# A change to a kernel

A Trainium2 kernel in raw Bass. Each change is traced through the code before it is run; then its result is given, and at the end why.

## The inputs

From the reference program:

~~~python
kernel_name = 'mk_adaln_d4_jaxref_r8_b0dc43'
~~~

The reference program's inputs, by name, type and shape:

~~~text
L0_attn_x: float32 [16, 256, 128]
L0_attn_w_qkv: float32 [128, 384]
L0_attn_w_out: float32 [128, 128]
L0_attn_bandha_gate: float32 [16, 8]
L0_ffn_gate_w: float32 [64, 128]
L0_ffn_gate_bias: float32 [64]
L0_ffn_w_gate: float32 [64, 128, 64]
L0_ffn_w_up: float32 [64, 128, 64]
L0_ffn_w_down: float32 [64, 64, 128]
L0_c: float32 [16, 128]
L0_wmod: float32 [128, 768]
L1_attn_Wq: float32 [128, 256]
L1_attn_Wk: float32 [128, 256]
L1_attn_Wv: float32 [128, 256]
L1_attn_Wo: float32 [256, 128]
L1_attn_lambda_q1: float32 [16, 8]
L1_attn_lambda_k1: float32 [16, 8]
L1_attn_lambda_q2: float32 [16, 8]
L1_attn_lambda_k2: float32 [16, 8]
L1_attn_rms_scale: float32 [16]
L1_ffn_Wfc_s: float32 [128, 512]
L1_ffn_bfc_s: float32 [512]
L1_ffn_Wproj_s: float32 [512, 128]
L1_ffn_bproj_s: float32 [128]
L1_ffn_Wr: float32 [128, 8]
L1_ffn_Wfc: float32 [8, 128, 512]
L1_ffn_bfc: float32 [8, 512]
L1_ffn_Wproj: float32 [8, 512, 128]
L1_ffn_bproj: float32 [8, 128]
L1_c: float32 [16, 128]
L1_wmod: float32 [128, 768]
L2_attn_Wq: float32 [128, 128]
L2_attn_bq: float32 [128]
L2_attn_Wk: float32 [8, 128]
L2_attn_Wv: float32 [8, 128]
L2_attn_bv: float32 [8]
L2_attn_Wo: float32 [128, 128]
L2_attn_bo: float32 [128]
L2_ffn_g1: float32 [128]
L2_ffn_g2: float32 [128]
L2_ffn_wq: float32 [128, 128]
L2_ffn_wk: float32 [128, 32]
L2_ffn_wv: float32 [128, 32]
L2_ffn_wo: float32 [128, 128]
L2_ffn_gate: float32 [128, 4]
L2_ffn_w1: float32 [4, 128, 384]
L2_ffn_w2: float32 [4, 384, 128]
L2_ffn_w3: float32 [4, 128, 384]
L2_c: float32 [16, 128]
L2_wmod: float32 [128, 768]
L3_attn_ln1_w: float32 [128]
L3_attn_ln1_b: float32 [128]
L3_attn_wq: float32 [128, 128]
L3_attn_bq: float32 [128]
L3_attn_wk: float32 [128, 128]
L3_attn_bk: float32 [128]
L3_attn_wv: float32 [128, 128]
L3_attn_bv: float32 [128]
L3_attn_wo: float32 [128, 128]
L3_attn_bo: float32 [128]
L3_attn_ln2_w: float32 [128]
L3_attn_ln2_b: float32 [128]
L3_attn_fc_w: float32 [128, 512]
L3_attn_fc_b: float32 [512]
L3_attn_proj_w: float32 [512, 128]
L3_attn_proj_b: float32 [128]
L3_ffn_w_router: float32 [8, 128]
L3_ffn_w1: float32 [8, 128, 176]
L3_ffn_w2: float32 [8, 176, 128]
L3_ffn_w3: float32 [8, 128, 176]
L3_c: float32 [16, 128]
L3_wmod: float32 [128, 768]
~~~

## The kernel

This version passes the check below. Parts that the changes do not touch are left out, as marked.

~~~python
from contextlib import ExitStack
import numpy as np
import concourse.bass as bass
from concourse import mybir
P = 128
F32 = mybir.dt.float32
BF16 = mybir.dt.bfloat16
ALU = mybir.AluOpType
ACT = mybir.ActivationFunctionType
AX = mybir.AxisListType.X
NB, T, D = 16, 256, 128
NTOK = NB * T
HD = 8
NEG = -1.0e30
# ... lines 15 to 18 left out
C_ID, C_MEAN, C_TRI, C_COS, C_SIN = 0, 128, 256, 384, 640
# ... lines 20 to 37 left out
    up, lo = np.array([2.0 ** 36, 2.0 ** -17, 0.0]), np.array([0.0, -2.0 ** -16, -2.0 ** 37])
    k[MAX0 - 32:MAX0 - 30] = 1.0
    for tile, row in ((0, 50 - 32), (1, 57 - 32)):
        for n in range(4):
            q[row + n, tile], k[row + n, tile] = i // 27 == n, -2.0 ** 64 * (i // 27 > n)
    row = FREE - 32
# ... lines 44 to 48 left out
def bits16(a):
    u = np.ascontiguousarray(a, np.float32).view(np.uint32)
    u = ((u + 0x7FFF + ((u >> 16) & 1)) >> 16).astype(np.uint16)
    return np.ascontiguousarray(u).view(np.float32)
class Chip:
    def __init__(self, nc, ctx, ins):
        self.nc, self.ctx, self.ins = nc, ctx, ins
        self.sems, self.free = {}, []
        self.XT = self.sb("XT", [P, NTOK])
        self.HT = self.sb("HT", [P, NTOK])
        self.CST = self.sb("CST", [P, C_END])
        self.MOD = self.sb("MOD", [P, 4, 6, NB])
# ... lines 61 to 63 left out
        self.bank = [ctx.enter_context(nc.psum_tensor(f"bank{i}", [P, 512], F32)) for i in range(8)]
        self.ID = self.CST[:, C_ID:C_ID + P]
        self.MEAN = self.CST[:, C_MEAN:C_MEAN + P]
    def sb(self, name, shape, dt=F32, ctx=None):
        return (ctx or self.ctx).enter_context(self.nc.sbuf_tensor(name, shape, dt))
    def sem(self, name):
        if name not in self.sems:
            self.sems[name] = self.ctx.enter_context(self.nc.semaphore(name))
        return self.sems[name]
def start_phase(c, x_in):
    nc, b = c.nc, c.bank
    G = 4
# ... lines 76 to 80 left out
        SG = c.sb("SGm", [P, 4, 2, NB], ctx=ctx)
# ... lines 82 to 86 left out
        x_turned, x_copied = c.sem("x_turned"), c.sem("x_copied")
        xv = x_in.rearrange("b (g p) d -> p (b g) d", p=P)
        block = ctx.enter_context(nc.Block())
        @block.sync
        def _(sp):
            sp.dma_start(c.CST[:, :], c.ins["consts"]).then_inc(const_in, 16)
            for g in range(NG):
                sp.dma_start(XS[:, g, :, :], xv[:, g * G:(g + 1) * G, :]).then_inc(x_landed[g], 16)
        @block.scalar
        def _(act):
            for l in range(4):
                act.dma_start(CT[:, l, :], c.ins[f"cT{l}"]).then_inc(mod_in, 16)
                act.dma_start(WM[:, l, :], c.ins[f"wmod{l}"]).then_inc(mod_in, 16)
            act.wait_ge(mod_in, 16 * 8)
            nc.scalar.activation(SC[:, :, :], CT[:, :, :], ACT.Silu).then_inc(silu_ready, 1)
        @block.gpsimd
        def _(pool):
            nc.gpsimd.memset(c.HALF[:, :], -0.5).then_inc(const_ready, 1)
            nc.gpsimd.memset(c.ONES[:, :], 1.0).then_inc(const_ready, 1)
        @block.tensor
        def _(pe):
            pe.wait_ge(const_in, 16)
            for g in range(NG):
                pe.wait_ge(x_landed[g], 16)
                if g >= 2:
                    pe.wait_ge(x_copied, g - 1)
                for k in range(G):
                    m = pe.transpose(b[g % 2][:, k * P:(k + 1) * P], XS[:, g, k, :], c.ID)
                m.then_inc(x_turned, 1)
            pe.wait_ge(silu_ready, 1)
            for l in range(4):
                for j in range(6):
                    m = pe.matmul(b[2][:, (l * 6 + j) * NB:(l * 6 + j + 1) * NB],
                                  WM[:, l, j * D:(j + 1) * D], SC[:, l, :], start=True, stop=True)
            m.then_inc(mod_mm, 1)
# ... lines 122 to 143 left out
    G = 4
# ... lines 145 to 149 left out
        block = ctx.enter_context(nc.Block())
        @block.tensor
        def _(pe):
            for g in range(NG):
                if g >= 2:
                    pe.wait_ge(o_copied, g - 1)
                for k in range(G):
                    t = g * G + k
                    m = pe.transpose(b[g % 2][:, k * P:(k + 1) * P], c.XT[:, t * P:(t + 1) * P], c.ID)
                m.then_inc(o_turned, 1)
        @block.vector
        def _(v):
            for g in range(NG):
                v.wait_ge(o_turned, g + 1)
                v.tensor_copy(XS[:, g, :, :].rearrange("p k d -> p (k d)"), b[g % 2][:, :]).then_inc(o_copied, 1)
        @block.sync
        def _(sp):
            for g in range(NG):
                sp.wait_ge(o_copied, g + 1)
                sp.dma_start(ov[:, g * G:(g + 1) * G, :], XS[:, g, :, :]).then_inc(o_out, 16)
            sp.wait_ge(o_out, 16 * NG)
class Signal:
    def __init__(self, sem):
        self.sem, self.base, self.per = sem, 0, 1
    def value(self, b, k=None):
        return b * self.per + (self.base + (self.per if k is None else k))
def after(eng, signal, b, k=None):
    value = signal.value(b, k)
    if not isinstance(value, int) or value > 0:
        eng.wait_ge(signal.sem, value)
def signals(c, **per):
    found = []
    for name, n in per.items():
        s = c.free.pop() if c.free else Signal(c.sem(name))
        s.per = n
        found.append(s)
    return found
def close(c, found, n=NB):
    for s in found:
        s.base += n * s.per
    c.free.extend(reversed(found))
def attention_phase(c, cfg):
    nc, bank = c.nc, c.bank
# ... lines 193 to 206 left out
    R2 = cfg["CW"] // P
# ... lines 208 to 216 left out
    with ExitStack() as ctx:
        sb = lambda name, shape, dt=F32: c.sb(cfg["name"] + name, shape, dt, ctx)
# ... lines 219 to 224 left out
        VE, RS, DG = sb("VE", [P, 2]), sb("RS", [P, 2]), sb("DG", [P, 2, P])
# ... lines 226 to 230 left out
        M2 = sb("M2", [HG, 2, 2, T], BF16)
# ... lines 232 to 246 left out
            HM, OH, SG, SGM, GATE = sb("HM", [P, P]), sb("OH", [P, T]), sb("SG", [P, 1]), sb("SGM", [P, P]), sb("GATE", [P, T])
        if diff:
            CX2 = sb("CX2", [P, 2, 4, VW])
            LQ = sb("LQ", [P, 4, 16, HD])
            LS, LE, NLAM = sb("LS", [P, 2, 16]), sb("LE", [P, 2, 16]), sb("NLAM", [P, 16])
            CSQ = sb("CSQ", [P, 2, 16, VW])
            CM, CR = sb("CM", [P, 2, 16]), sb("CR", [P, 2, 16])
        w_in, zeroed, vx_ones, sg_ready, sgm_ready, gate_mm, gate_ready, ls_ready, le_ready, lam_ready = (
            c.sem(cfg["name"][0:2] + n) if n in ("w_in", "zeroed", "vx_ones") else c.sem(n)
            for n in ("w_in", "zeroed", "vx_ones", "sg_ready", "sgm_ready", "gate_mm", "gate_ready",
                      "ls_ready", "le_ready", "lam_ready"))
        rows_in, rows_ready = c.sem(cfg["name"][0:2] + "rows_in"), c.sem(cfg["name"][0:2] + "rows_ready")
        S = signals(c, mean_ready=int(centered), xc_ready=int(centered), sq_ready=1, var_ready=1, ve_ready=1, rs_ready=1, dg_ready=1, bc_ready=1,
                    xn_ready=1, h_ready=1, qk_ready=QK, qk_copied=QK, half_ready=int(bool(rope)), rope_ready=int(bool(rope)),
                    hi_ready=R, res_ready=R, mid_ready=R, lo_ready=R, parts_sent=16 * 14, parts_sent_1=16 * 12 * (R - 1),
                    v_ready=1, v_copied=1, s_ready=NH, s_used=NH, nmq_ready=4 * int(causal), mt_ready=2, mhi_ready=2, mlo_ready=2, m_sent_0=16 * 2, m_sent_1=16 * 2,
                    st_ready=NH, p_ready=NH, pv_done=NU, ct_ready=NS, t_ready=NS, rc_ready=NS, cx_ready=NS,
                    dif_ready=2 * NS * DF, csq_ready=DF, cm_ready=2 * DF, cr_ready=DF, cxn_ready=DF,
# ... lines 265 to 290 left out
        tok = lambda b: slice(b * T, (b + 1) * T) if isinstance(b, int) else bass.ds(b * T, T)
        one = lambda b: slice(b, b + 1) if isinstance(b, int) else bass.ds(b, 1)
# ... lines 293 to 326 left out
        block = ctx.enter_context(nc.Block())
# ... lines 328 to 766 left out
def tok(b, n=T):
    return slice(b * n, (b + 1) * n) if isinstance(b, int) else bass.ds(b * n, n)
def one(b):
    return slice(b, b + 1) if isinstance(b, int) else bass.ds(b, 1)
def norm_phase(c, cfg, NT, LG=None, prefetch=()):
    nc, bank, SRC, centered = c.nc, c.bank, cfg["nsrc"], cfg["ncentered"]
    E = cfg.get("E", 0) if LG is not None else 0
    with ExitStack() as ctx:
        sb = lambda name, shape, dt=F32: c.sb(cfg["name"] + "n" + name, shape, dt, ctx)
        XC, SQ, XN = sb("XC", [P, 4, T]), sb("SQ", [P, 2, T]), sb("XN", [P, T])
        H = sb("H", [P, 4, T])
        VE, RS, DG = sb("VE", [P, 2, 2]), sb("RS", [P, 2, 2]), sb("DG", [P, 2, 2, P])
        COL, WR = sb("COL", [P, 2]), sb("WR", [P, max(E, 1)])
        S = signals(c, n_mean=int(centered), n_xc=int(centered), n_sq=1, n_var=1, n_ve=1, n_rs=1, n_dg=1, n_bc=1, n_xn=1,
                    n_h=1, n_copied=1, n_logits=int(E > 0), n_lg=int(E > 0))
        mean, xc, sq, var, ve, rs, dg, bc, xn, hr, copied, logits, lg = S
        w_in = c.sem(cfg["name"] + "n_w_in")
# ... lines 784 to 794 left out
        block = ctx.enter_context(nc.Block())
        @block.sync
        def _(sp):
            for dst, src in loads:
                sp.dma_start(dst, c.ins[src]).then_inc(w_in, 16)
            for dst, src, sem in prefetch:
                sp.dma_start(dst, c.ins[src]).then_inc(sem, 16)
# ... lines 802 to 833 left out
        def _(pool):
            def step(t, m):
                if has(-1, t):
                    d = (m - 1) % 2
                    after(pool, ve, t - 1)
                    after(pool, dg, t - 3)
                    nc.gpsimd.tensor_tensor(RS[:, d, :], VE[:, d, :], c.HALF[:, 0:2], ALU.pow).then_inc(rs.sem, 1)
            steps(pool, step)
        @block.scalar
        def _(act):
            def step(t, m):
                if has(0, t):
                    if centered:
                        after(act, xc, t)
                    after(act, var, t - 2)
                    nc.scalar.activation(SQ[:, m % 2, :], XC[:, m, :] if centered else SRC[:, tok(t)], ACT.Square).then_inc(sq.sem, 1)
                if has(-4, t):
                    after(act, hr, t - 4)
                    nc.scalar.copy(NT[:, tok(t - 4)], H[:, m % 4, :]).then_inc(copied.sem, 1)
            steps(act, step)
# ... lines 854 to 898 left out
NT_TILES = NTOK // P
def combine_phase(c, cfg, LG, CB3, CBF):
    nc, bank, E, name = c.nc, c.bank, cfg["E"], cfg["name"]
    N = NT_TILES
    G = 8
    with ExitStack() as ctx:
        sb = lambda nm, shape, dt=F32: c.sb(name + "c" + nm, shape, dt, ctx)
        PB, W = sb("PB", [P, N, E]), sb("W", [P, N, E])
        R1, R2, R3, R4 = (sb(f"R{k}", [P, N]) for k in range(4))
        GG = G if E == 64 else E
        KEY = sb("KEY", [P, N, GG])
        RK, SELG, CMP = sb("RK", [P, N, GG]), sb("SELG", [P, N, GG]), sb("CMP", [P, N, GG, GG])
        EP = min(E, 32)
# ... lines 912 to 915 left out
            SFC, BIAS, M8 = sb("SFC", [P, N, E]), sb("BIAS", [P, E]), sb("M8", [P, N, 8])
            T1, SEL = sb("T1", [P, N, E]), sb("SEL", [P, N, E])
            M1, M2, CNT, GB = (sb(nm, [P, N, 8]) for nm in ("M1", "M2", "CNT", "GB"))
            RUN = sb("RUN", [P, N, E])
        r_in, r_act, r_step, r_run, r_pos, r_val, r_t, r_hi, r_res, r_mid, r_lo, r_z, r_tm = (
            c.sem("r_" + nm) for nm in ("in", "act", "step", "run", "pos", "val", "t", "hi", "res", "mid", "lo", "z", "tm"))
        base = c.counts
        b0 = dict(base)
        block = ctx.enter_context(nc.Block())
        bc3 = lambda a, n: a.unsqueeze(2).to_broadcast([P, N, n])
        loads = [(BIAS[:, :], "rbias")] if E == 64 else []
        @block.sync
        def _(sp):
            for dst, src in loads:
                sp.dma_start(dst, c.ins[src]).then_inc(r_in, 16)
        @block.gpsimd
        def _(pool):
            nc.gpsimd.memset(CB3[:, :, :], 0.0).then_inc(r_z, 1)
# ... lines 934 to 978 left out
        def _(v):
            count = [b0["step"]]
            def then(ins):
                count[0] += 1
                ins.then_inc(r_step, 1)
                v.wait_ge(r_step, count[0])
# ... lines 985 to 994 left out
            if E == 64:
                v.wait_ge(r_act, b0["act"] + 1)
                g4 = lambda a: a.rearrange("p n (g k) -> p (n g) k", g=8)
                gb = lambda a: a.rearrange("p n g -> p (n g)").unsqueeze(2).to_broadcast([P, N * 8, 8])
                sfc = g4(SFC[:, :, :])
# ... lines 1000 to 1034 left out
                    last = v.scalar_tensor_tensor(w, bank[q][:, :], cfg["CAP"] - 0.5, w, ALU.is_lt, ALU.mult)
# ... lines 1036 to 1069 left out
def experts_phase(c, cfg, NT, W1, W3, W2, CB3, CBF, w_in, nw):
    nc, bank, name = c.nc, c.bank, cfg["name"]
    NCH, sel, glu, fn = cfg["NCH"], cfg["sel"], cfg["glu"], cfg["fn"]
    F = 512
    NI = NTOK // F
    new = [s is not None and (m == 0 or sel[m - 1] != s) for m, s in enumerate(sel)]
    NBC = sum(new)
    kth = [sum(new[:m + 1]) - 1 for m in range(NCH)]
    gated = [s is not None for s in sel]
    NGT = sum(gated)
# ... lines 1080 to 1083 left out
    with ExitStack() as ctx:
        sb = lambda nm, shape, dt=F32: c.sb(name + "e" + nm, shape, dt, ctx)
        SG, HS, T1 = sb("SG", [P, 2, F]), sb("HS", [P, 4, F]), sb("T1", [P, F])
# ... lines 1087 to 1094 left out
        S = signals(c, e_g=NCH, e_u=NCH * int(glu), e_act=NCH, e_bc=NBC, e_t1=NCH * int(glu), e_hs=NGT, e_dn=NCH,
# ... lines 1096 to 1108 left out
        block = ctx.enter_context(nc.Block())
        @block.sync
        def _(sp):
            for dst, src in small:
                sp.dma_start(dst, c.ins[src]).then_inc(s_in, 16)
        @block.gpsimd
        def _(pool):
            if NBC:
                nc.gpsimd.dma_start(SELB[:, :, :].rearrange("p k x -> p (k x)"), c.ins[cfg["selector"]]).then_inc(sel_in, 16)
        @block.tensor
        def _(pe):
# ... lines 1120 to 1123 left out
            def up(i, j, m):
# ... lines 1125 to 1140 left out
            def down(i, j, m):
                if gated[m]:
                    after(pe, hs_ready, i, gi[m] + 1)
                else:
                    after(pe, act_done, i, m + 1)
                if m == 0:
                    after(pe, y_used, i - 2)
                mm = pe.matmul(bank[6 + j][:, :], W2[:, m, :], HS[:, m % 4, :], start=(m == 0), stop=(m == NCH - 1 and CBF is None))
                mm.then_inc(dn_done.sem, 1)
                if m == NCH - 1 and CBF is not None:
                    pe.matmul(bank[6 + j][:, :], BPJ[:, :], CBF[:, tok(i, F)], start=False, stop=True).then_inc(y_ready.sem, 1)
# ... lines 1152 to 1162 left out
        def _(act):
            act.wait_ge(s_in, 16 * len(small))
            def step(i, j):
                for m in range(NCH):
                    q = (j * NCH + m) % 2
                    after(act, g_ready, i, m + 1)
                    if glu:
                        after(act, t1_ready, i, m - 1)
                    elif gated[m]:
                        after(act, hs_ready, i - 1 if m == 0 else i, gi[(m - 1) % NCH])
                    if not gated[m]:
                        slot_used(act, i, m)
                    dst = HS[:, m % 4, :] if not gated[m] else SG[:, q, :]
                    nc.scalar.activation(dst, bank[q][:, :], fn, bias=FB[:, m:m + 1] if cfg.get("hbias") else 0.0)\
                        .then_inc(act_done.sem, 1)
            steps(act, step)
        @block.vector
        def _(v):
# ... lines 1181 to 1217 left out
def linear_attention_phase(c, NT):
    nc, bank = c.nc, c.bank
    N = NT_TILES
    with ExitStack() as ctx:
        sb = lambda nm, shape, dt=F32: c.sb("l" + nm, shape, dt, ctx)
        WQKV, BIAS, WO, BO = sb("WQKV", [P, 384]), sb("BIAS", [1, 384]), sb("WO", [P, P]), sb("BO", [P, 1])
        X, V, RL, EX, FQK = sb("X", [P, 2, P]), sb("V", [P, 2, P]), sb("RL", [P, 256]), sb("EX", [P, 256]), sb("F", [P, 2, 256])
        M1, M2 = sb("M1", [P, 2, 8, 8, 16]), sb("M2", [P, 16, 8, 8])
        KV, KS, NUM, DQ = sb("KV", [P, 8, 8]), sb("KS", [P, 8]), sb("NUM", [P, 16, 8]), sb("DQ", [P, 16, 8])
        DN, RD, AT, ATT = sb("DN", [P, 16]), sb("RD", [P, 16]), sb("AT", [P, 2, P]), sb("ATT", [P, P])
        w_in = c.sem("l_w_in")
        S = signals(c, l_x=1, l_p=1, l_v=1, l_rl=1, l_ex=1, l_f=1, l_m1=1, l_kv=1, l_ks=1, l_m2=1, l_num=1,
                    l_dq=1, l_dn=2, l_rd=1, l_at=1, l_t=1, l_att=1, l_o=1, l_y=1)
        xr, pr, vr, rl, ex, fr, m1, kv, ks, m2, num, dq, dn, rd, at, tr, att, orr, yr = S
# ... lines 1232 to 1241 left out
        block = ctx.enter_context(nc.Block())
        @block.sync
        def _(sp):
            for dst, src in loads:
                sp.dma_start(dst, c.ins[src]).then_inc(w_in, 16)
        @block.scalar
        def _(act):
            def step(t, p):
                if has(1, t):
# ... lines 1251 to 1256 left out
                    nc.scalar.copy(V[:, 1 - p, :], bank[1 - p][:, 256:384]).then_inc(vr.sem, 1)
                if has(-1, t):
                    after(act, tr, t - 1)
                    after(act, orr, t - 2)
                    nc.scalar.copy(ATT[:, :], bank[2][:, 0:P]).then_inc(att.sem, 1)
                if has(2, t):
                    b, j = t + 2, p
                    after(act, pr, b - 2)
                    nc.scalar.copy(X[:, j, :], NT[:, tok(b, P)]).then_inc(xr.sem, 1)
            steps(act, step)
        @block.tensor
        def _(pe):
            pe.wait_ge(w_in, 16 * len(loads))
            def step(t, p):
                if has(-1, t):
# ... lines 1272 to 1274 left out
                    pe.transpose(bank[2][:, 0:P], AT[:, j, :], c.ID).then_inc(tr.sem, 1)
# ... lines 1276 to 1286 left out
        def _(pool):
            def step(t, p):
                if has(1, t):
                    b, j = t + 1, 1 - p
                    fk = FQK[:, j, P:2 * P].rearrange("p (h d) -> p d h", d=8).unsqueeze(2).to_broadcast([P, 8, 8, 16])
                    vv = V[:, j, :].rearrange("p (h e) -> p e h", e=8).unsqueeze(1).to_broadcast([P, 8, 8, 16])
                    after(pool, vr, b)
                    after(pool, fr, b)
                    after(pool, kv, b - 2)
                    nc.gpsimd.tensor_tensor(M1[:, j, :, :, :], fk, vv, ALU.mult).then_inc(m1.sem, 1)
            steps(pool, step)
        @block.vector
        def _(v):
            v.wait_ge(w_in, 16 * len(loads))
            def step(t, p):
                if has(1, t):
# ... lines 1303 to 1306 left out
                    v.scalar_tensor_tensor(FQK[:, j, :], EX[:, :], 1.0, RL[:, :], ALU.min, ALU.add).then_inc(fr.sem, 1)
                if has(0, t):
                    after(v, m1, t)
                    after(v, m2, t - 1)
                    v.tensor_reduce(KV[:, :, :], M1[:, p, :, :, :], AX, ALU.add).then_inc(kv.sem, 1)
                    after(v, dq, t - 1)
                    v.tensor_reduce(KS[:, :], FQK[:, p, P:2 * P].rearrange("p (h d) -> p d h", d=8), AX, ALU.add).then_inc(ks.sem, 1)
                if has(0, t):
# ... lines 1315 to 1317 left out
                    v.tensor_tensor(DQ[:, :, :], FQK[:, p, 0:P].rearrange("p (h d) -> p h d", d=8),
                                    KS[:, :].unsqueeze(1).to_broadcast([P, 16, 8]), ALU.mult).then_inc(dq.sem, 1)
                    after(v, kv, t)
                    after(v, num, t - 1)
                    v.tensor_tensor(M2[:, :, :, :], fq, kve, ALU.mult).then_inc(m2.sem, 1)
                    after(v, dq, t)
                    v.tensor_reduce(DN[:, :], DQ[:, :, :], AX, ALU.add).then_inc(dn.sem, 1)
                    after(v, m2, t)
                    v.tensor_reduce(NUM[:, :, :], M2[:, :, :, :], AX, ALU.add).then_inc(num.sem, 1)
                    after(v, dn, t, 1)
                    v.tensor_scalar(DN[:, :], DN[:, :], 1e-6, None, ALU.add).then_inc(dn.sem, 1)
                    after(v, dn, t)
                    v.reciprocal(RD[:, :], DN[:, :]).then_inc(rd.sem, 1)
# ... lines 1331 to 1335 left out
                if has(0, t):
# ... lines 1337 to 1339 left out
                    v.tensor_tensor(AT[:, p, :].rearrange("p (h e) -> p h e", h=16), NUM[:, :, :],
                                    RD[:, :].unsqueeze(2).to_broadcast([P, 16, 8]), ALU.mult).then_inc(at.sem, 1)
            steps(v, step)
    close(c, S, N)
def ffn(c, cfg):
    with ExitStack() as ctx:
        sb = lambda nm, shape, dt=F32: c.sb(cfg["name"] + nm, shape, dt, ctx)
        NCH, E = cfg["NCH"], cfg.get("E")
        NT = sb("NT", [P, NTOK])
        W1, W2 = sb("W1", [P, NCH * P]), sb("W2", [P, NCH, P])
        W3 = sb("W3", [P, NCH * P]) if cfg["glu"] else None
        w_in = c.sem(cfg["name"] + "w_in")
        loads = [(W1[:, :], cfg["w1"], w_in), (W2[:, :, :].rearrange("p m d -> p (m d)"), cfg["w2"], w_in)]
        if cfg["glu"]:
            loads.append((W3[:, :], cfg["w3"], w_in))
        CB3 = sb("CB3", [P, 2 if E == 64 else 1, NTOK], BF16) if E else None
        CBF = sb("CBF", [8, NTOK]) if cfg.get("ebias") else None
        with ExitStack() as inner:
            LG = c.sb(cfg["name"] + "LG", [P, NT_TILES, E], F32, inner) if E else None
            norm_phase(c, cfg, NT, LG, loads)
# ... lines 1360 to 1365 stand in the diff
        c = Chip(nc, ctx, ins)
        nc.disable_value_cache = True
        start_phase(c, ins["x"])
        ln = dict(centered=True, eps=1e-5)
        xnorm = dict(nsrc=c.XT, ncentered=True, neps=1e-5)
        hnorm = dict(nsrc=c.HT, ncentered=True, neps=1e-5)
# ... lines 1372 to 1379 stand in the diff
                    sel=[m // 4 for m in range(32)] + [None] * 4, glu=False, fn=ACT.Gelu_apprx_tanh,
                    w1="w1_1", w2="w2_1", selector="sel1", hbias="hb1", ybias="yb1", ebias="eb1"))
        attention_phase(c, dict(ln, name="a2", score_slots=8, layer=2, NH=16, HK=1, HV=1, VW=8, CW=128, causal=False,
                                bq="bq2", bv="bv2", bo="bo2", wq="wq2", wk="wk2", wv="wv2", wo="wo2", src=c.XT, dst=c.XT))
        norm_phase(c, dict(xnorm, name="h2", layer=2, nmod=3), c.HT)
        attention_phase(c, dict(name="a4", score_slots=8, layer=2, centered=False, eps=rms["neps"], NH=16, HK=16, HV=4, VW=8, CW=128,
                                causal=True, rope=True, plain=True, gain="g1", wq="wq4", wk="wk4", wv="wv4", wo="wo4",
                                src=c.HT, dst=c.HT))
        ffn(c, dict(rms, name="f2", layer=2, gmod=5, ngain="g2", wr="wr2", E=4, renorm=True, NCH=12,
                    sel=[m // 3 for m in range(12)], glu=True, fn=ACT.Silu, w1="w1_2", w3="w3_2", w2="w2_2",
                    selector="sel2", plus=True))
        norm_phase(c, dict(xnorm, name="h3", layer=3, nmod=0), c.HT)
        with ExitStack() as part:
            NT = c.sb("NT3", [P, NTOK], F32, part)
            norm_phase(c, dict(hnorm, name="i3", ngain="ln1w", nshift="ln1b"), NT)
            linear_attention_phase(c, NT)
        ffn(c, dict(hnorm, name="f4", layer=3, gmod=2, ngain="ln2w", nshift="ln2b", NCH=4, sel=[None] * 4, glu=False,
                    fn=ACT.Gelu, w1="w1_4", w2="w2_4", hbias="hb4", ybias="yb4", plus=True))
        ffn(c, dict(xnorm, name="f3", layer=3, nmod=3, gmod=5, wr="wr3", E=8, renorm=False, NCH=11,
                    sel=list(range(11)), glu=True, fn=ACT.Silu, w1="w1_3", w3="w3_3", w2="w2_3", selector="sel3"))
        end_phase(c, out)
def layout(x):
# ... lines 1402 to 1431 left out
    swap = lambda w: w.reshape(D, -1, 2, HD // 2)[:, :, ::-1].reshape(w.shape)
    wq, wk = x["L2_ffn_wq"], np.repeat(x["L2_ffn_wk"].reshape(D, 4, HD), 4, axis=1).reshape(D, -1)
    i["wq4"] = f(np.concatenate([heads(wq, 16), heads(swap(wq), 16)], 1))
    i["wk4"] = f(np.concatenate([heads(wk, 16), heads(swap(wk), 16)], 1))
    i["wv4"], i["wo4"], i["g1"], i["g2"] = f(np.repeat(x["L2_ffn_wv"].reshape(D, 4, 1, HD), 2, axis=2).reshape(D, -1)), f(x["L2_ffn_wo"]), col(x["L2_ffn_g1"]), col(x["L2_ffn_g2"])
    i["wqkv3"] = f(np.concatenate([x[f"L3_attn_w{k}"] for k in "qkv"], 1))
    i["bqkv3"] = f(np.concatenate([x[f"L3_attn_b{k}"] for k in "qkv"]).reshape(1, -1))
    i["wo3"], i["bo3"] = f(x["L3_attn_wo"]), col(x["L3_attn_bo"])
    for n in ("ln1", "ln2"):
        i[n + "w"], i[n + "b"] = col(x[f"L3_attn_{n}_w"]), col(x[f"L3_attn_{n}_b"])
# ... lines 1442 to 1448 stand in the diff
    i["hb1"] = f(np.concatenate([chunks(x["L1_ffn_bfc"]), chunks(x["L1_ffn_bfc_s"])], 1))
    i["wr1"], i["yb1"], i["eb1"] = f(x["L1_ffn_Wr"]), col(x["L1_ffn_bproj_s"]), f(x["L1_ffn_bproj"])
    i["w1_2"], i["w3_2"], i["w2_2"], i["wr2"] = up(x["L2_ffn_w1"]), up(x["L2_ffn_w3"]), down(x["L2_ffn_w2"]), f(x["L2_ffn_gate"])
# ... lines 1452 to 1459 stand in the diff
        for p in range(P):
            s[(m * P + p) // width % 32:P:32, m, p] = 1.0
    return s.reshape(P, -1)
def kernel(**inputs):
    import concourse.bacc as _bacc
    from concourse.bass_utils import run_bass_kernel_spmd as _run
    nc = _bacc.Bacc("TRN2", target_bir_lowering=False, num_devices=1)
    arrays = layout(inputs)
    ins = {n: nc.dram_tensor(f"in_{n}", a.shape, mybir.dt.from_np(a.dtype), kind="ExternalInput").ap()
# ... lines 1469 to 1473 left out
~~~

## The check

Each version is built for the chip and then run in the instruction-level simulator with its race detector on. The run must end, and the outputs must be finite and agree with the reference within bounds. A version can fail by a data race, a semaphore race, a deadlock, NaN or inf, wrong values, a read of memory that it has not written, or a refusal by the build. The simulator fills memory that was never written with NaN and refuses most reads of bytes that still belong to an earlier tile.

## Change 1, to the kernel above

~~~diff
--- before.py
+++ after.py
@@ -1360,6 +1360,342 @@
             if E:
                 combine_phase(c, cfg, LG, CB3, CBF)
         experts_phase(c, cfg, NT, W1, W3, W2, CB3, CBF, w_in, len(loads))
+def sparse_ffn(c, cfg):
+    nc, bank = c.nc, c.bank
+    E, N, CAP = 64, NT_TILES, cfg["CAP"]
+    G, NQ = 8, 16
+    ROW, DUMMY = D + E, P
+    NC4 = N // 4
+    with ExitStack() as outer:
+        ob = lambda nm, shape, dt=F32: c.sb("s" + nm, shape, dt, outer)
+        W13, W2 = ob("W13", [P, E, P]), ob("W2", [P, E // 2, P])
+        IDX = ob("IDX", [P, E], mybir.dt.int32)
+        w_in = c.sem("s_w_in")
+        XW = nc.dram_tensor("rows_and_weights", (DUMMY + NTOK, ROW), F32, kind="Internal").ap()
+        ACC = [nc.dram_tensor(f"sums{a}", (DUMMY + NTOK, D), F32, kind="Internal").ap() for a in range(2)]
+        NT = c.HT
+        with ExitStack() as ctx:
+            sb = lambda nm, shape, dt=F32: c.sb("r" + nm, shape, dt, ctx)
+            LG = sb("LG", [P, N, E])
+            norm_phase(c, cfg, NT, LG, [(W13[:, :, :].rearrange("p e x -> p (e x)"), "w13_0", w_in),
+                                        (W2[:, :, :].rearrange("p e x -> p (e x)"), cfg["w2"], w_in)])
+            XTM, ZT = sb("XTM", [P, N, ROW]), sb("ZT", [P, D])
+            PB, SFC, T1 = sb("PB", [P, N, E]), sb("SFC", [P, N, E]), sb("T1", [P, N, E])
+            BIAS, M8 = sb("BIAS", [P, E]), sb("M8", [P, N, 8])
+            M1, M2, CNT, GB, KEY, RK, SELG = (sb(nm, [P, N, 8]) for nm in ("M1", "M2", "CNT", "GB", "KEY", "RK", "SELG"))
+            CMP = sb("CMP", [P, N, G, G])
+            R1, R2 = sb("R1", [P, N]), sb("R2", [P, N])
+            SEL, RUN = sb("SEL", [P, N, E], BF16), sb("RUN", [P, N, E], BF16)
+            LOW, ONE = sb("LOW", [P, P], BF16), sb("ONE", [P, P], BF16)
+            DG = sb("DG", [P, N, E], BF16)
+            DA, DB = (LG[:, :, :].rearrange("p n e -> p (n e)").bitcast(BF16)[:, h * N * E:(h + 1) * N * E].rearrange("p (n e) -> p n e", e=E)
+                      for h in range(2))
+            OHA, OHB = sb("OHA", [P, N // 4 * G, 16, 8], BF16), sb("OHB", [P, 16, N // 4, E], BF16)
+            TAB = sb("TAB", [P, 28])
+            TS = sb("TS", [P, 8, 16])
+            LH = CMP[:, 0:16, :, :].rearrange("p n a b -> p (n a b)").rearrange("p (g a b) -> p g a b", g=8, a=8)
+            V1, V2 = sb("V1", [P, E]), sb("V2", [P, E])
+            S = signals(c, s_r_in=48, s_zeroed=4, s_zero_out=64, s_xw_out=64, s_pb=1, s_x_turned=8, s_x_copied=8, s_sel=1, s_run=N - 1,
+                        s_pos=4, s_step=0, s_w=1, s_hot=16, s_hot_used=4, s_lh=1, s_flipped=1)
+            (r_in, zeroed, zero_out, xw_out, pb_ready, x_turned, x_copied, sel_ready, run_ready, pos_ready, step_done, w_ready, hot_ready,
+             hot_used, lh_ready, flipped) = S
+            U32 = T1[:, :, :].bitcast(mybir.dt.int32)
+            A32 = SFC[:, :, :].bitcast(mybir.dt.int32)
+            bc3 = lambda a, n: a.unsqueeze(2).to_broadcast([P, N, n])
+            block = ctx.enter_context(nc.Block())
+            @block.sync
+            def _(sp):
+                sp.dma_start(BIAS[:, :], c.ins["rbias"]).then_inc(r_in.sem, 16)
+                sp.dma_start(TAB[:, :], c.ins["slots"]).then_inc(r_in.sem, 16)
+                sp.dma_start(DG[:, :, :].rearrange("p n e -> p (n e)").bitcast(F32), c.ins["tiles"]).then_inc(r_in.sem, 16)
+                after(sp, zeroed, 0, 1)
+                for a in range(2):
+                    sp.dma_start(ACC[a].rearrange("(n p) d -> p n d", p=P),
+                                 ZT[:, :].unsqueeze(1).to_broadcast([P, N + 1, D])).then_inc(zero_out.sem, 16)
+                sp.dma_start(XW[0:DUMMY, 0:D], ZT[:, :]).then_inc(zero_out.sem, 16)
+                sp.dma_start(XW[0:DUMMY, D:ROW], ZT[:, 0:E]).then_inc(zero_out.sem, 16)
+                after(sp, w_ready, 0, 1)
+                after(sp, x_copied, 0, 8)
+                for q in range(4):
+                    sp.dma_start(XW[DUMMY + q * 8 * P:DUMMY + (q + 1) * 8 * P, :].rearrange("(n p) d -> p n d", p=P),
+                                 XTM[:, 8 * q:8 * q + 8, :]).then_inc(xw_out.sem, 16)
+                after(sp, xw_out, 0, 16 * 4)
+                after(sp, zero_out, 0, 16 * 4)
+            @block.gpsimd
+            def _(pool):
+                nc.gpsimd.memset(ZT[:, :], 0.0).then_inc(zeroed.sem, 1)
+                nc.gpsimd.memset(RUN[:, 0, :], 0.0).then_inc(zeroed.sem, 1)
+                nc.gpsimd.memset(ONE[:, :], 1.0).then_inc(zeroed.sem, 1)
+                nc.gpsimd.tensor_copy(LOW[:, :], c.CST[:, C_TRI:C_TRI + P]).then_inc(zeroed.sem, 1)
+            @block.scalar
+            def _(act):
+                nc.scalar.activation(PB[:, :, :], LG[:, :, :], ACT.Sigmoid).then_inc(pb_ready.sem, 1)
+                for g in range(8):
+                    after(act, x_turned, 0, g + 1)
+                    nc.scalar.copy(XTM[:, 4 * g:4 * g + 4, 0:D], bank[g % 2][:, :].rearrange("p (n d) -> p n d", n=4)).then_inc(x_copied.sem, 1)
+            @block.tensor
+            def _(pe):
+                for g in range(8):
+                    if g >= 2:
+                        after(pe, x_copied, 0, g - 1)
+                    for k in range(4):
+                        t = 4 * g + k
+                        mm = pe.transpose(bank[g % 2][:, k * P:(k + 1) * P], NT[:, t * P:(t + 1) * P], c.ID)
+                    mm.then_inc(x_turned.sem, 1)
+                after(pe, zeroed, 0, 4)
+                after(pe, sel_ready, 0, 1)
+                after(pe, run_ready, 0, N - 1)
+                flat = lambda a, q: a[:, 8 * q:8 * q + 8, :].rearrange("p n e -> p (n e)")
+                for q in range(4):
+                    pe.matmul(bank[4 + q][:, :], LOW[:, :], flat(SEL, q), start=True, stop=False)
+                    pe.matmul(bank[4 + q][:, :], ONE[:, :], flat(RUN, q), start=False, stop=True).then_inc(pos_ready.sem, 1)
+                for k in range(4):
+                    after(pe, hot_ready, 0, 4 * (k + 1))
+                    for n in range(NC4):
+                        for g in range(G):
+                            mm = pe.matmul(bank[2 + g // 4][:, g % 4 * P:(g % 4 + 1) * P], OHA[:, G * n + g, :, :].rearrange("p a e -> p (a e)"), OHB[:, :, n, 8 * g:8 * g + 8],
+                                           start=(k == n == 0 and g % 4 == 0), stop=(k == 3 and n == NC4 - 1), skip_group_check=True)
+                    mm.then_inc(hot_used.sem, 1)
+                after(pe, lh_ready, 0, 1)
+                after(pe, x_copied, 0, 8)
+                for g in range(G):
+                    mm = pe.matmul(bank[0][:, 8 * g:8 * g + 8], LH[:, g, :, :].rearrange("p a b -> p (a b)"), TAB[:, 16:24], start=True, stop=True)
+                mm.then_inc(flipped.sem, 1)
+            @block.vector
+            def _(v):
+                count = [0]
+                def then(ins):
+                    count[0] += 1
+                    ins.then_inc(step_done.sem, 1)
+                    after(v, step_done, 0, count[0])
+                after(v, r_in, 0, 16 * 3)
+                after(v, pb_ready, 0, 1)
+                g4 = lambda a: a.rearrange("p n (g k) -> p (n g) k", g=8)
+                gb = lambda a: a.rearrange("p n g -> p (n g)").unsqueeze(2).to_broadcast([P, N * 8, 8])
+                pg = lambda a: a.rearrange("p n g -> p (n g)")
+                sfc = g4(SFC[:, :, :])
+                then(v.tensor_tensor(SFC[:, :, :], PB[:, :, :], BIAS[:, :].unsqueeze(1).to_broadcast([P, N, E]), ALU.add))
+                then(v.tensor_reduce(pg(M1[:, :, :]), sfc, AX, ALU.max))
+                then(v.tensor_tensor(g4(T1[:, :, :]), sfc, gb(M1[:, :, :]), ALU.is_equal))
+                then(v.tensor_reduce(pg(CNT[:, :, :]), g4(T1[:, :, :]), AX, ALU.add))
+                then(v.scalar_tensor_tensor(T1[:, :, :], T1[:, :, :], NEG, SFC[:, :, :], ALU.mult, ALU.add))
+                then(v.tensor_reduce(pg(M2[:, :, :]), g4(T1[:, :, :]), AX, ALU.max))
+                then(v.tensor_scalar(CNT[:, :, :], CNT[:, :, :], 1.5, None, ALU.is_gt))
+                then(v.tensor_scalar(GB[:, :, :], CNT[:, :, :], -1.0, 1.0, ALU.mult, ALU.add))
+                then(v.tensor_tensor(CNT[:, :, :], CNT[:, :, :], M1[:, :, :], ALU.mult))
+                then(v.tensor_tensor(M2[:, :, :], M2[:, :, :], GB[:, :, :], ALU.mult))
+                then(v.tensor_tensor(M2[:, :, :], M2[:, :, :], CNT[:, :, :], ALU.add))
+                then(v.tensor_tensor(KEY[:, :, :], M1[:, :, :], M2[:, :, :], ALU.add))
+                for a in range(G):
+                    if a:
+                        v.tensor_tensor(CMP[:, :, a, 0:a], KEY[:, :, 0:a], KEY[:, :, a:a + 1].to_broadcast([P, N, a]), ALU.is_ge)
+                    made = v.tensor_tensor(CMP[:, :, a, a:G], KEY[:, :, a:G], KEY[:, :, a:a + 1].to_broadcast([P, N, G - a]), ALU.is_gt)
+                then(made)
+                then(v.tensor_reduce(RK[:, :, :], CMP[:, :, :, :], AX, ALU.add))
+                then(v.tensor_scalar(SELG[:, :, :], RK[:, :, :], 3.5, None, ALU.is_lt))
+                then(v.tensor_scalar(GB[:, :, :], SELG[:, :, :], -NEG, NEG, ALU.mult, ALU.add))
+                then(v.tensor_tensor(g4(T1[:, :, :]), sfc, gb(GB[:, :, :]), ALU.add))
+                for n in range(N):
+                    made = v.max(M8[:, n, :], T1[:, n, :])
+                then(made)
+                for n in range(N):
+                    made = v.match_replace(SFC[:, n, :], M8[:, n, :], T1[:, n, :], 3.0 * NEG)
+                then(made)
+                then(v.tensor_tensor(SEL[:, :, :], SFC[:, :, :], T1[:, :, :], ALU.not_equal))
+                v.tensor_copy(RUN[:, 1, :], SEL[:, 0, :]).then_inc(run_ready.sem, 1)
+                for n in range(2, N):
+                    after(v, run_ready, 0, n - 1)
+                    v.tensor_tensor(RUN[:, n, :], RUN[:, n - 1, :], SEL[:, n - 1, :], ALU.add).then_inc(run_ready.sem, 1)
+                v.tensor_copy(V1[:, :], SEL[:, 0, :]).then_inc(sel_ready.sem, 1)
+                then(v.tensor_tensor(PB[:, :, :], PB[:, :, :], SEL[:, :, :], ALU.mult))
+                then(v.tensor_reduce(R1[:, :], PB[:, :, :], AX, ALU.add))
+                then(v.tensor_scalar(R1[:, :], R1[:, :], 1e-20, None, ALU.add))
+                then(v.reciprocal(R2[:, :], R1[:, :]))
+                then(v.tensor_scalar(R2[:, :], R2[:, :], 2.5, None, ALU.mult))
+                v.tensor_tensor(XTM[:, :, D:ROW], PB[:, :, :], bc3(R2[:, :], E), ALU.mult).then_inc(w_ready.sem, 1)
+                after(v, pos_ready, 0, 4)
+                for q in range(4):
+                    made = v.scalar_tensor_tensor(U32[:, 8 * q:8 * q + 8, :], SEL[:, 8 * q:8 * q + 8, :], -4096.0,
+                                                  bank[4 + q][:, :].rearrange("p (n e) -> p n e", n=8), ALU.mult, ALU.add)
+                then(made)
+                then(v.tensor_scalar(A32, U32, 4, None, ALU.arith_shift_right))
+                then(v.tensor_copy(DA, A32))
+                then(v.tensor_scalar(A32, U32, 15, None, ALU.bitwise_and))
+                then(v.tensor_copy(DB, A32))
+                g8 = lambda a, part: a[:, part, :].rearrange("p n (g e) -> p (n g) e", g=G)
+                for k in range(4):
+                    part = slice(k * NC4, (k + 1) * NC4)
+                    if k:
+                        after(v, hot_used, 0, k)
+                    for a in range(8):
+                        v.tensor_scalar(OHA[:, :, a, :], g8(DA, part), a - 256.0, TAB[:, 24:25], ALU.is_equal, ALU.mult)
+                        made = v.tensor_scalar(OHA[:, :, 8 + a, :], g8(DA, part), a - 256.0, None, ALU.is_equal)
+                    made.then_inc(hot_ready.sem, 1)
+                    for b in range(16):
+                        made = v.tensor_scalar(OHB[:, b, :, :], DB[:, part, :], float(b), None, ALU.is_equal)
+                    made.then_inc(hot_ready.sem, 1)
+                    after(v, hot_ready, 0, 4 * k + 2)
+                    for a in range(8):
+                        made = v.tensor_tensor(OHA[:, :, 8 + a, :], OHA[:, :, 8 + a, :], g8(DG, part), ALU.mult)
+                    made.then_inc(hot_ready.sem, 2)
+                after(v, hot_used, 0, 4)
+                same = TAB[:, 0:8].unsqueeze(1).to_broadcast([P, 64, 8])
+                for h in range(2):
+                    made = v.tensor_tensor(SFC[:, 8 * h:8 * h + 8, :].rearrange("p n e -> p (n e)").rearrange("p (x e) -> p x e", e=8),
+                                           bank[2 + h][:, :].rearrange("p (x e) -> p x e", e=8), same, ALU.mult)
+                then(made)
+                then(v.tensor_reduce(TS[:, :, :].rearrange("p g b -> p (g b)"),
+                                     SFC[:, 0:16, :].rearrange("p n e -> p (n e)").rearrange("p (x e) -> p x e", e=8), AX, ALU.add))
+                v.tensor_tensor(LH, TS[:, :, :].unsqueeze(2).to_broadcast([P, 8, 8, 16]),
+                                TAB[:, 8:16].unsqueeze(1).unsqueeze(3).to_broadcast([P, 8, 8, 16]), ALU.mult).then_inc(lh_ready.sem, 1)
+                after(v, flipped, 0, 1)
+                then(v.tensor_copy(V1[:, :], bank[0][:, 0:E]))
+                then(v.tensor_scalar(V2[:, :], V1[:, :], 0.5, TAB[:, 26:27], ALU.is_gt, ALU.mult))
+                then(v.scalar_tensor_tensor(IDX[:, :], V1[:, :], TAB[:, 25:26], V2[:, :], ALU.add, ALU.add))
+                step_done.per = count[0]
+        with ExitStack() as ctx:
+            sb = lambda nm, shape, dt=F32: c.sb("x" + nm, shape, dt, ctx)
+            XG, XT4, SG, HM = sb("XG", [P, 4, 4, ROW]), sb("XGT", [P, 2, 4, P]), sb("SG", [P, 2, 4, 64]), sb("HM", [P, 2, 4, 64])
+            HTR, Y, LD = sb("HTR", [P, 2, 2, P]), sb("Y", [P, 4, 4, D]), sb("LD", [P, N, 2, D])
+            LS = sb("LS", [P, 2, 4, D])
+            S2 = signals(c, **{f"s_sums{g}": 32 for g in range(8)},
+                         s_turned=NQ, s_t_copied=NQ, s_up=NQ, s_silu=NQ, s_h=NQ, s_h_turned=NQ, s_h_copied=NQ, s_down=NQ, s_y=NQ,
+                         s_summed=8, s_sum_turned=8, s_x=16)
+            rows_in, added, sums_in = [c.sem(f"s_rows{k}") for k in range(4)], [c.sem(f"s_added{a}") for a in range(2)], S2[0:8]
+            (turned, turned_copied, up_done, silu_done, h_done, h_turned, h_copied, down_done, y_copied, summed, sum_turned, x_updated) = S2[8:]
+            block = ctx.enter_context(nc.Block())
+            @block.gpsimd
+            def _(pool):
+                def gather(q):
+                    for e in range(4 * q, 4 * q + 4):
+                        nc.gpsimd.indirect_dma_start(XG[:, q % 4, e % 4, :], None, XW[:, :], bass.IndirectOffsetOnAxis(IDX[:, e:e + 1], 0),
+                                                     bounds_check=DUMMY + NTOK - 1, oob_is_err=True).then_inc(rows_in[q % 4], 16)
+                def scatter(q):
+                    after(pool, y_copied, 0, q + 1)
+                    for e in range(4 * q, 4 * q + 4):
+                        if e >= 2:
+                            pool.wait_ge(added[e % 2], 16 * (e // 2))
+                        nc.gpsimd.indirect_dma_start(ACC[e % 2][:, :], bass.IndirectOffsetOnAxis(IDX[:, e:e + 1], 0), Y[:, q % 4, e % 4, :], None,
+                                                     bounds_check=DUMMY + NTOK - 1, oob_is_err=True, compute_op=ALU.add).then_inc(added[e % 2], 16)
+                for q in range(4):
+                    gather(q)
+                for q in range(NQ):
+                    scatter(q)
+                    if q + 4 < NQ:
+                        gather(q + 4)
+            @block.tensor
+            def _(pe):
+                pe.wait_ge(w_in, 32)
+                for t in range(NQ + 3):
+                    q = t
+                    if q < NQ:
+                        pe.wait_ge(rows_in[q % 4], 64 * (q // 4 + 1))
+                        if q >= 2:
+                            after(pe, turned_copied, 0, q - 1)
+                        for k in range(4):
+                            mm = pe.transpose(bank[q % 2][:, k * P:(k + 1) * P], XG[:, q % 4, k, 0:D], c.ID)
+                        mm.then_inc(turned.sem, 1)
+                    q = t - 1
+                    if 0 <= q < NQ:
+                        after(pe, turned_copied, 0, q + 1)
+                        if q >= 2:
+                            after(pe, h_done, 0, q - 1)
+                        for k in range(4):
+                            mm = pe.matmul(bank[2 + q % 2][:, k * P:(k + 1) * P], XT4[:, q % 2, k, :], W13[:, 4 * q + k, :], start=True, stop=True)
+                        mm.then_inc(up_done.sem, 1)
+                    q = t - 2
+                    if 0 <= q < NQ:
+                        after(pe, h_done, 0, q + 1)
+                        if q >= 2:
+                            after(pe, h_copied, 0, q - 1)
+                        for k in range(2):
+                            mm = pe.transpose(bank[4 + q % 2][:, k * P:(k + 1) * P],
+                                              HM[:, q % 2, 2 * k:2 * k + 2, :].rearrange("p e i -> p (e i)"), c.ID)
+                        mm.then_inc(h_turned.sem, 1)
+                    q = t - 3
+                    if 0 <= q < NQ:
+                        after(pe, h_copied, 0, q + 1)
+                        if q >= 2:
+                            after(pe, y_copied, 0, q - 1)
+                        for k in range(4):
+                            half = slice(64 * (k % 2), 64 * (k % 2) + 64)
+                            mm = pe.matmul(bank[6 + q % 2][:, k * P:(k + 1) * P], HTR[half, q % 2, k // 2, :], W2[half, 2 * q + k // 2, :],
+                                           start=True, stop=True)
+                        mm.then_inc(down_done.sem, 1)
+                for g in range(8):
+                    after(pe, summed, 0, g + 1)
+                    if g >= 2:
+                        after(pe, x_updated, 0, 2 * (g - 1))
+                    for k in range(4):
+                        mm = pe.transpose(bank[g % 2][:, k * P:(k + 1) * P], LS[:, g % 2, k, :], c.ID)
+                    mm.then_inc(sum_turned.sem, 1)
+            @block.scalar
+            def _(act):
+                for t in range(NQ + 1):
+                    q = t
+                    if q < NQ:
+                        after(act, turned, 0, q + 1)
+                        if q >= 2:
+                            after(act, up_done, 0, q - 1)
+                        nc.scalar.copy(XT4[:, q % 2, :, :].rearrange("p k t -> p (k t)"), bank[q % 2][:, :]).then_inc(turned_copied.sem, 1)
+                    q = t - 1
+                    if q >= 0:
+                        after(act, up_done, 0, q + 1)
+                        if q >= 2:
+                            after(act, h_done, 0, q - 1)
+                        nc.scalar.activation(SG[:, q % 2, :, :], bank[2 + q % 2][:, :].rearrange("p (k x) -> p k x", k=4)[:, :, 0:64], ACT.Silu)\
+                            .then_inc(silu_done.sem, 1)
+            @block.vector
+            def _(v):
+                for t in range(NQ + 2):
+                    q = t
+                    if q < NQ:
+                        after(v, silu_done, 0, q + 1)
+                        v.wait_ge(rows_in[q % 4], 64 * (q // 4 + 1))
+                        if q >= 2:
+                            after(v, h_turned, 0, q - 1)
+                        for k in range(4):
+                            made = v.scalar_tensor_tensor(HM[:, q % 2, k, :], SG[:, q % 2, k, :], XG[:, q % 4, k, D + 4 * q + k:D + 4 * q + k + 1],
+                                                          bank[2 + q % 2][:, k * P + 64:(k + 1) * P], ALU.mult, ALU.mult)
+                        made.then_inc(h_done.sem, 1)
+                    q = t - 1
+                    if 0 <= q < NQ:
+                        after(v, h_turned, 0, q + 1)
+                        if q >= 2:
+                            after(v, down_done, 0, q - 1)
+                        v.tensor_copy(HTR[:, q % 2, :, :].rearrange("p k t -> p (k t)"), bank[4 + q % 2][:, 0:2 * P]).then_inc(h_copied.sem, 1)
+                    q = t - 2
+                    if 0 <= q < NQ:
+                        after(v, down_done, 0, q + 1)
+                        if q >= 4:
+                            for a in range(2):
+                                v.wait_ge(added[a], 16 * 2 * (q - 3))
+                        v.tensor_copy(Y[:, q % 4, :, :].rearrange("p k d -> p (k d)"), bank[6 + q % 2][:, :]).then_inc(y_copied.sem, 1)
+                l = cfg["layer"]
+                def update(g):
+                    after(v, sum_turned, 0, g + 1)
+                    for n in range(2):
+                        b = 2 * g + n
+                        v.scalar_tensor_tensor(c.XT[:, tok(b)], bank[g % 2][:, n * T:(n + 1) * T], c.MOD[:, l, cfg["gmod"], one(b)], c.XT[:, tok(b)],
+                                               ALU.mult, ALU.add).then_inc(x_updated.sem, 1)
+                for g in range(8):
+                    after(v, sums_in[g], 0, 32)
+                    if g >= 2:
+                        after(v, sum_turned, 0, g - 1)
+                    v.tensor_tensor(LS[:, g % 2, :, :], LD[:, 4 * g:4 * g + 4, 0, :], LD[:, 4 * g:4 * g + 4, 1, :], ALU.add).then_inc(summed.sem, 1)
+                    if g:
+                        update(g - 1)
+                update(7)
+            @block.sync
+            def _(sp):
+                for a in range(2):
+                    sp.wait_ge(added[a], 16 * E // 2)
+                for g in range(8):
+                    for a in range(2):
+                        sp.dma_start(LD[:, 4 * g:4 * g + 4, a, :], ACC[a][DUMMY + 4 * g * P:DUMMY + 4 * (g + 1) * P, :].rearrange("(n p) d -> p n d", p=P))\
+                            .then_inc(sums_in[g].sem, 16)
+    close(c, S, 1)
+    close(c, S2, 1)
 _OUT = (NB, T, D)
 def build(nc, ins, out):
     with ExitStack() as ctx:
@@ -1372,8 +1708,7 @@
         rms = dict(nsrc=c.HT, ncentered=False, neps=1.1920928955078125e-07)
         attention_phase(c, dict(ln, name="a0", score_slots=8, layer=0, NH=16, HK=16, HV=16, VW=8, CW=128, causal=True,
                                 gate="gate0", wq="wq0", wk="wk0", wv="wv0", wo="wo0", src=c.XT, dst=c.XT))
-        ffn(c, dict(xnorm, name="f0", layer=0, nmod=3, gmod=5, wr="wr0", E=64, CAP=128, NCH=32,
-                    sel=list(range(32)), glu=True, fn=ACT.Silu, w1="w1_0", w3="w3_0", w2="w2_0", selector="sel0"))
+        sparse_ffn(c, dict(xnorm, name="f0", layer=0, nmod=3, gmod=5, wr="wr0", E=64, CAP=128, w2="w2_0"))
         attention_phase(c, dict(ln, name="a1", score_slots=21, layer=1, NH=32, HK=32, HV=16, VW=16, CW=256, causal=True, diff=True,
                                 cscale="cscale", wq="wq1", wk="wk1", wv="wv1", wo="wo1", src=c.XT, dst=c.XT))
         ffn(c, dict(xnorm, name="f1", layer=1, nmod=3, gmod=5, wr="wr1", E=8, renorm=True, NCH=36,
@@ -1442,7 +1777,8 @@
     up = lambda w: f(w.transpose(1, 0, 2).reshape(D, -1))
     down = lambda w: f(w.reshape(-1, P, D).transpose(1, 0, 2).reshape(P, -1))
     chunks = lambda b: f(b.reshape(-1, P).T)
-    i["w1_0"], i["w3_0"], i["w2_0"] = up(x["L0_ffn_w_gate"]), up(x["L0_ffn_w_up"]), down(x["L0_ffn_w_down"])
+    i["w13_0"], i["w2_0"] = up(np.concatenate([x["L0_ffn_w_gate"], x["L0_ffn_w_up"]], 2)), down(x["L0_ffn_w_down"])
+    i["slots"], i["tiles"] = slot_tables(), bits16(np.broadcast_to(np.repeat(np.arange(NT_TILES), 64), (P, NT_TILES * 64)))
     i["wr0"], i["rbias"] = f(x["L0_ffn_gate_w"].T), f(np.broadcast_to(x["L0_ffn_gate_bias"], (P, 64)))
     i["w1_1"] = f(np.concatenate([up(x["L1_ffn_Wfc"]), x["L1_ffn_Wfc_s"]], 1))
     i["w2_1"] = f(np.concatenate([down(x["L1_ffn_Wproj"]), down(x["L1_ffn_Wproj_s"])], 1))
@@ -1452,8 +1788,15 @@
     i["w1_3"], i["w3_3"], i["w2_3"], i["wr3"] = up(x["L3_ffn_w1"]), up(x["L3_ffn_w3"]), down(x["L3_ffn_w2"]), f(x["L3_ffn_w_router"].T)
     i["w1_4"], i["w2_4"] = f(x["L3_attn_fc_w"]), down(x["L3_attn_proj_w"])
     i["hb4"], i["yb4"] = chunks(x["L3_attn_fc_b"]), col(x["L3_attn_proj_b"])
-    i["sel0"], i["sel1"], i["sel2"], i["sel3"] = selector(64, 64, 32), selector(8, 128, 8), selector(4, 128, 4), selector(8, 176, 11)
+    i["sel1"], i["sel2"], i["sel3"] = selector(8, 128, 8), selector(4, 128, 4), selector(8, 176, 11)
     return i
+def slot_tables():
+    s, r = np.zeros((P, 28), np.float32), np.arange(P)
+    w, a, e = r // 64, r // 8 % 8, r % 8
+    for k in range(8):
+        s[:, k], s[:, 8 + k], s[:, 16 + k] = e == k, a == k, (e == k) * np.where(w, 128.0, 1.0)
+    s[:, 24], s[:, 25], s[:, 26] = r + 1, r, 127 - r
+    return s
 def selector(E, width, n):
     s = np.zeros((P, n, P), np.float32)
     for m in range(n):
~~~

### Trace

1. Hunks.
- Hunk 1 adds `sparse_ffn`: DRAM `XW`, `ACC[0..1]`; a routing block (banks 0-7, signals `S`) ending in `IDX`; an expert block (indirect gather and scatter-add, banks 0-7, `S2`, `rows_in`, `added`).
- Hunk 2 calls it in place of `ffn` for layer 0.
- Hunk 3: host arrays `w13_0`, `slots`, `tiles`.
- Hunk 4: drops `sel0`, adds `slot_tables`.

2. SBUF, bytes per partition. Persistent: XT 16384, HT 16384, MOD 1536, CST above 2560; the rest is left out. Outer: W13 32768, W2 16384, IDX 256, so 49408. Routing block: LG 8192, XTM 32·192·4 = 24576, ZT 512, PB/SFC/T1 24576, BIAS 256, M8 1024, seven [32,8] tiles 7168, CMP 8192, R1/R2 256, SEL/RUN 8192, LOW/ONE 512, DG 4096, OHA 64·16·8·2 = 16384, OHB 16·8·64·2 = 16384, TAB 112, TS 512, V1/V2 512, so 121456. The known total is about 207700 against about 212992 usable, a gap of roughly 5 KiB that the unprinted parts of CST and lines 61 to 63 must fit in. The total cannot be formed; a refusal is possible. The expert block needs about 12288+4096+2048+2048+2048+8192+32768+4096 = 67584, well inside.

3. `NT = c.HT`: `norm_phase` reads `nsrc=c.XT` and writes HT, and a later call passes `c.HT` as target too, before its readers. `w_in` receives two prefetch DMAs, 32, and `pe.wait_ge(w_in, 32)` is the full count.

4. Routing block waits. `r_in` 48 is the full count of three DMAs. `zeroed` 1 covers ZT, 4 covers RUN[0], ONE, LOW. `x_turned`/`x_copied`: group g=2 on bank 0 waits `x_copied` ≥ 1, g=7 waits 6. The final `bank[0]` matmuls wait `x_copied` 8. `DA`/`DB` overwrite LG, whose reader, the Sigmoid, is behind `pb_ready`.

5. RUN chain. `SEL` is written under `then`. n=2 waits `run_ready` 1 and reads RUN[1] and SEL[1]; n=31 waits 30; PE waits 31. `V1` is written with `sel_ready`, which PE waits on before `flipped`, and the vector engine waits on `flipped` before rewriting `V1`.

6. `hot_ready`: per k the increments are 1, 1, 2. The vector wait is 4k+2 (2, 6, 10, 14), the PE wait 4(k+1) (4, 8, 12, 16). Each value is landed on exactly, total 16 = `s_hot`. Rewrites of OHA/OHB for k=1..3 wait `hot_used` k. `step_done.per = count[0]` is set before `close`.

7. Banks 2 and 3. `start` is set only at k=n=0 for g=0 and g=4. The Trainium skill, PSUM — Partial Sum Buffer, allows several groups in one bank when only the first matmul issued carries the first flag and the columns are disjoint; g%4 gives columns 0, 128, 256, 384. The moving operand `OHB[:, :, n, 8g:8g+8]` is 16·8 = 128 columns, the stationary OHA row is 128 contiguous.

8. Index values. A selected token with position pos gives U = pos − 4096; the shift gives pos//16 − 256, matched to a − 256 for a<8, so pos<128 = CAP. Unselected tokens give DA ≥ 0 and match nothing. −256..−249 are exact in bf16; smaller values that round stay at or below −256 only for pos<16. The diagonal mask and the flip give V1[r] = (p+1) + 128·tile with r = 16a+b. IDX = V1 + r + (127−r) = 128 + 128·tile + p when filled, and r (a zero dummy row) when empty. Indices are unique within one DMA. Whether `C_TRI` is strictly triangular in this orientation is left out.

9. Expert block, gathers. `rows_in[q%4]` gets 64 per gather; PE and vector wait 64·(q//4+1), a full count. `gather(q+4)` overwrites XG[q%4] after `scatter(q)` waited `y_copied` q+1, which follows `down_done`, `h_copied`, `h_turned`, `h_done` of q, so both readers of XG are done.

10. Scatters. e=2 waits `added[0]` 16, e=63 waits `added[1]` 496; each accumulator has one DMA in flight. `Y[q%4]` rewrite at q=4 waits 32 on both, scatter(0) finished; q=15 waits 384, scatter(11) finished. SP waits 16·64//2 = 512. At the end of vector step t the Y copy for q=t−2 needs scatter(q−4), whose own needs lie earlier, so no cycle forms.

11. Banks 0/1, 2/3, 4/5. Bank q%2 is rewritten after `turned_copied` q−1. Bank 2+q%2 is read by the Silu, then by the vector engine after `silu_done`, and rewritten after `h_done` q−1. HM rewrite waits `h_turned` q−1, HTR rewrite waits `down_done` q−1. The tail transposes follow `summed`, long after the last copy from banks 0/1; g=2 waits `x_updated` 2.

12. The down matmuls. `half = slice(64 * (k % 2), 64 * (k % 2) + 64)`. For q=0: k=0 reads `HTR[0:64]`, `W2[0:64]` and writes bank 6 columns 0:128; k=1 reads partitions 64:128 and writes bank 6 columns 128:256; k=2 is back on 0:64, k=3 on 64:128. The stationary operand has 128 columns, so each output covers all 128 partitions. Is anything between k=0 and k=1? Only the last `mm` carries `down_done`, and no wait stands inside the loop.

13. The Trainium skill, TensorE: Matmul & The Clock Gate, says the row tile follows the start partition of the operands and that matmuls on distinct row groups run concurrently, starting a few ns apart. So k=0 is row tile 0 and k=1 is row tile 64. The Trainium skill, PSUM — Partial Sum Buffer, says different row tiles may not access one bank at the same time, software must synchronise them, and two such writes into one bank × quadrant raise the collision error. Disjoint columns do not help. Here both tiles write bank 6, all four quadrants, back to back, for every q from 0 to 15 (bank 7 on odd q). The values themselves are laid out correctly: expert 4q+k has its 64 hidden rows in half k%2 of chunk 2q + k//2.

14. Remaining operands. GpSimd touches no PSUM; each vector instruction takes at most one PSUM tensor; the accumulating DMA is issued from GpSimd. The int32 outputs of fp32 arithmetic are small exact integers. The bf16 outputs of `tensor_tensor` adds in RUN hold counts up to 31; on a builder check for these the Trainium skill does not say.

15. Weighing. The semaphore counts close and the index arithmetic yields the intended rows. Two risks remain. The routing block's SBUF sum lies near the limit and would be met first, at build, but it is only possible. The unsynchronised writes from row tiles 0 and 64 into bank 6 occur on every schedule, at the first down projection. The forecast is a PSUM bank conflict there.

Verdict before the run: it fails with a data race (chance of passing: 27 in 100).

### Result

The version failed with a data race.

~~~text
PsumBankConflict: PSUM bank conflict (core 0): PE WRITE(bank6) and the earlier PE WRITE(bank6) both use PSUM bank 6, partitions 0-31, and nothing orders them: the earlier instruction is PE instruction #2874 and engine PE is only synchronized with PE instructions through #2863. PSUM collision: two Tensor Engine matmuls from different row tiles (stationary operands at SBUF partitions 0 and 64, tiling mode 64x128) write the same PSUM bank quadrant (partitions 0-127 and 0-127) without ordering. The PE array runs different row tiles of one tiling mode concurrently; on trn2 this is NRT error 1004 (PSUM_COLLISION) at 4 or more fp32 columns per matmul and silently wrong sums at 1-2 columns.
Prior Instruction I-8767 :  PE Matmult wait:S[st_ready]>=257 out=[dt.float32@bank6_set:[[512, 128], [1, 128]]] in=[dt.float32@sW2_set:[[4096, 64], [1, 128]], dt.float32@xHTR_set:[[512, 64], [1, 128]]] start_tensor_calc=True stop_tensor_calc=True tile_size=(64, 128) tile_position=(0, 0) 
Current Instruction I-8768 :  PE Matmult out=[dt.float32@bank6_set+128:[[512, 128], [1, 128]]] in=[dt.float32@sW2_set+262144:[[4096, 64], [1, 128]], dt.float32@xHTR_set+32768:[[512, 64], [1, 128]]] start_tensor_calc=True stop_tensor_calc=True tile_size=(64, 128) tile_position=(64, 0) 
~~~

## Trying a fix

Steps 12 and 13 already found this fault. I-8767 is the k=0 down matmul, tile_position (0, 0), and I-8768 the k=1 one, tile_position (64, 0); both write bank6, partitions 0-127, unordered. A repair can order the two row tiles in each bank while keeping the two-bank rotation, so a PE wait goes between them.

~~~diff
--- before.py
+++ after.py
@@ -1561,7 +1561,8 @@
             S2 = signals(c, **{f"s_sums{g}": 32 for g in range(8)},
                          s_turned=NQ, s_t_copied=NQ, s_up=NQ, s_silu=NQ, s_h=NQ, s_h_turned=NQ, s_h_copied=NQ, s_down=NQ, s_y=NQ,
-                         s_summed=8, s_sum_turned=8, s_x=16)
+                         s_summed=8, s_sum_turned=8, s_x=16, s_half_down=NQ)
             rows_in, added, sums_in = [c.sem(f"s_rows{k}") for k in range(4)], [c.sem(f"s_added{a}") for a in range(2)], S2[0:8]
-            (turned, turned_copied, up_done, silu_done, h_done, h_turned, h_copied, down_done, y_copied, summed, sum_turned, x_updated) = S2[8:]
+            (turned, turned_copied, up_done, silu_done, h_done, h_turned, h_copied, down_done, y_copied, summed, sum_turned, x_updated,
+             half_down) = S2[8:]
             block = ctx.enter_context(nc.Block())
             @block.gpsimd
@@ -1618,8 +1619,12 @@
                         if q >= 2:
                             after(pe, y_copied, 0, q - 1)
-                        for k in range(4):
+                        for k in (0, 2, 1, 3):
+                            if k == 1:
+                                after(pe, half_down, 0, q + 1)
                             half = slice(64 * (k % 2), 64 * (k % 2) + 64)
                             mm = pe.matmul(bank[6 + q % 2][:, k * P:(k + 1) * P], HTR[half, q % 2, k // 2, :], W2[half, 2 * q + k // 2, :],
                                            start=True, stop=True)
+                            if k == 2:
+                                mm.then_inc(half_down.sem, 1)
                         mm.then_inc(down_done.sem, 1)
                 for g in range(8):
~~~

Row tile 0 finishes k=0 and k=2 before row tile 64 starts k=1 and k=3; `down_done` still follows the last matmul. The next use of that bank waits for `y_copied`, and the next q uses the other bank. `half_down` gains one increment per q, 16 in all, matching NQ. The extra semaphore likely comes from `c.free`. The remaining risk is a hidden fault later in the scatter-add, the final sums or the numerical comparison, which outweighs the risk of the new wait. Chance of passing: 83 in 100.

The patched version passed the check.

The pass confirms that `half_down` orders the two row tiles in the simulator; the patched version was not run on a chip. The patch cures the fault: the wait before k=1 supplies just the missing order. It gives up the overlap of the two row tiles within each q, and keeps the sparse layer and the two-bank rotation. That the extra semaphore comes from `c.free` rests on left-out lines. No other printed place needs the same mend.

## Why change 1 failed

The rule stands in the Trainium skill, PSUM — Partial Sum Buffer: matmuls from different row tiles may not write one bank at once, software must order them, and other columns of the same bank × quadrant still collide. Before the change, layer 0 went through `experts_phase`, whose down matmul takes `W2[:, m, :]` and `HS[:, m % 4, :]` over all 128 partitions, so no second row tile existed there.

By that page a chip would raise the collision error at 128 columns per matmul (not run).

The trace in hindsight. The forecast before the run was right, and steps 12 and 13 decided it. One clause of step 8 is wrong: a selected token has `DA` between −256 and −1, pos<16 gives exactly −256, and all of these are exact in bf16, so there are no "smaller values that round"; the forecast does not rest on it. The failing run already settles the SBUF doubt of steps 2 and 15: the kernel was built and ran into the expert block. The patched version leaves the routing block, `LOW` and `RUN` untouched and passes, which settles, for the simulator, the `C_TRI` orientation of step 8 and the bf16 adds of step 14. Steps 2, 3 and 8 rested on left-out lines.

To carry over. When matmuls in one loop slice their operands at different start partitions (0 and 64 here), list the PSUM bank each one writes. Different row tiles of one tiling mode that write the same PSUM bank quadrant need different banks, or a wait or an explicit drain between them; disjoint columns of one bank are not enough.
